# A change to a kernel

A Trainium2 kernel in raw Bass. Each change is traced through the code before it is run; then its result is given, and at the end why.

## The inputs

The reference program's inputs, by name, type and shape:

~~~text
L0_attn_a_x: float32 [4, 1024, 256]
L0_attn_a_q_w: float32 [256, 256]
L0_attn_a_q_b: float32 [256]
L0_attn_a_k_w: float32 [256, 256]
L0_attn_a_k_b: float32 [256]
L0_attn_a_v_w: float32 [256, 256]
L0_attn_a_v_b: float32 [256]
L0_attn_a_o_w: float32 [256, 256]
L0_attn_a_o_b: float32 [256]
L0_attn_b_Wq: float32 [256, 256]
L0_attn_b_bq: float32 [256]
L0_attn_b_Wk: float32 [256, 256]
L0_attn_b_bk: float32 [256]
L0_attn_b_Wv: float32 [256, 256]
L0_attn_b_bv: float32 [256]
L0_attn_b_Wo: float32 [256, 256]
L0_attn_b_bo: float32 [256]
L0_ffn_sw1: float32 [2, 256, 176]
L0_ffn_sb1: float32 [2, 176]
L0_ffn_sw2: float32 [2, 176, 256]
L0_ffn_sb2: float32 [2, 256]
L0_ffn_rw1: float32 [32, 256, 176]
L0_ffn_rb1: float32 [32, 176]
L0_ffn_rw2: float32 [32, 176, 256]
L0_ffn_rb2: float32 [32, 256]
L0_ffn_router_w: float32 [256, 32]
L0_ffn_router_b: float32 [32]
~~~

## The kernel

This version passes the check below. Parts that the changes do not touch are left out, as marked.

~~~python
from contextlib import ExitStack
import numpy as np
import concourse.bass as bass
from concourse import mybir
F32 = mybir.dt.float32
F32R = mybir.dt.float32r
BF16 = mybir.dt.bfloat16
U32 = mybir.dt.uint32
ALU = mybir.AluOpType
ACT = mybir.ActivationFunctionType
AX = mybir.AxisListType
ds = bass.ds
P = 128
B, T, D = 4, 1024, 256
H, HD = 16, 16
NL = 2
NTOK = B * T
NT = NTOK // P
BLK = 512
NBLK = NTOK // BLK
TPB = BLK // P
KD = D // P
EPS = 1e-5
NEG = -(2.0 ** 100)
NE, NSH, TOPK, HID = 32, 2, 6, 176
NCS = 3
HIDS = NCS * P
HC = HID // 2
HB = 97
TT, TJ = 384, 3
NTILE = 96
RW = 320
ID = D + NE
TRASH = TT
REG0 = TRASH + TOPK * P
STRIDE = NTOK + TT
NROWS = REG0 + NE * STRIDE
ROUTE = (("base", NE), ("trash", 8), ("ids", NT))
TABLE = (("lincl", NE * NE), ("thr", 11), ("tau", 1), ("tau_rows", 1))
W1, W2 = KD * HID, 2 * D
W2ROWS = 112
EARLY = 10
UPB = T // BLK
HG = 4
NU = B * H // HG
NQB = T // P
SROWS = 68
NPHASE = 4
ENGINES = 5
def max_jobs():
    jobs = []
    for i in range(NQB):
        first = 0
        if i >= 4:
            jobs += [(i, 0, BLK, [h]) for h in range(HG)]
            first = BLK
        w = (i + 1) * P - first
        per = min(HG, BLK // w)
        jobs += [(i, first, w, list(range(h, min(h + per, HG)))) for h in range(0, HG, per)]
    return jobs
def columns(layout):
    at = 0
    for n, w in layout:
        yield n, at, at + w
        at += w
def route_tasks(u):
    return (8, 3, 3, 1)[u % 4] if u >= 4 else 0
def step_at(u):
    return NJ + 1 + sum(NJ + 3 + route_tasks(v) for v in range(u))
def job_task(u, j):
    return step_at(u - 1) + (j if j < OUT0_AT else j + 1) if u else j
def max_task(u):
    return step_at(u - 1) + NJ + 1 if u else NJ
def out_task(u, qt):
    if qt == 0:
        return step_at(u) + (OUT0_AT if u < NU - 1 else 0)
    return step_at(u) + (NJ + 2 if u < NU - 1 else 1) + route_tasks(u)
def route_task(b, k):
    if b == B - 1:
        return out_task(NU - 1, 1) + 1 + k
    stage = 0 if k < 8 else 1 if k < 11 else 2 if k < 14 else 3
    u = 4 * b + 4 + stage
    return step_at(u) + (NJ + 2 if u < NU - 1 else 1) + k - (0, 8, 11, 14)[stage]
def stack_count(L, turn, r):
    return (L * (6, 5, 5)[r] + turn + 1) * 112
def exp_slots():
    return [(qt, kb, BLK if kb < 4 * qt else BLK - (kb - 4 * qt) * P)
            for qt in range(T // BLK) for kb in range(4 * qt + 4)]
MAX_JOBS = max_jobs()
SLOTS = exp_slots()
NJ, NS = len(MAX_JOBS), len(SLOTS)
MAX_SLOTS = 8
OUT0_AT = NJ * 7 // MAX_SLOTS
LAYER_TASKS = out_task(NU - 1, 1) + 1 + 16
JOB_BANKS = (4, 5, 7)
CHAIN = 205
XB = KD * 2 * BLK
def task_bank(n):
    return JOB_BANKS[n % 3]
PRODUCTS = ((0, 0), (0, 1), (1, 0))
Q_SCALE = HD ** -0.5
def build(nc, a, out):
    qks = nc.dram_tensor("qks_scratch", (2, 2, NU, 64, T), F32, kind="Internal").ap()
    vds = nc.dram_tensor("v_scratch", (NU, P, NQB, HG * 32), F32, kind="Internal").ap()
    xd = nc.dram_tensor("x_scratch", (NTOK, D), F32, kind="Internal").ap()
    xtd = nc.dram_tensor("xT_scratch", (NBLK, P, XB), F32, kind="Internal").ap()
    rows = nc.dram_tensor("expert_rows", (NROWS, RW), F32, kind="Internal").ap()
    acc = [nc.dram_tensor(f"expert_sum{i}", (NTOK + TT, D), F32, kind="Internal").ap() for i in range(2)]
    wsd = nc.dram_tensor("shared_weights_scratch", (P, NCS * 512), F32, kind="Internal").ap()
    tabd = nc.dram_tensor("tile_table_scratch", (P, 2), U32, kind="Internal").ap()
    w2d = nc.dram_tensor("w2_scratch", (NE, W2ROWS, W2), F32, kind="Internal").ap()
    rows_scratch = nc.dram_tensor("rows_scratch", (NL, 2, SROWS - 48, T), F32, kind="Internal").ap()
    ctx = ExitStack()
    with ctx:
        def sb(name, shape, dt):
            return ctx.enter_context(nc.sbuf_tensor(name, shape, dt))
        def sem(name):
            return ctx.enter_context(nc.semaphore(name))
# ... lines 119 to 137 left out
        x = sb("x", [P, NT * D], F32)
        xb = x[:, 0:2048].rearrange("p (r t d) -> p r t d", r=2, t=TPB)
        mT = x[:, 2048:4096].rearrange("p (r k t) -> p r k t", r=2, k=KD)
        lgt = x[:, 3072:3328].rearrange("p (t e) -> p t e", e=NE)
# ... lines 142 to 160 left out
        pexp = work[:, 8192:12288].rearrange("p (r h t) -> p r h t", r=4, h=2)
        xn = work[:, 8192:10240].rearrange("p (r t d) -> p r t d", r=2, t=TPB)
        fqk = work[:, 0:2048].rearrange("p (r f t) -> p r f t", r=2, f=2)
        vst = work[:, 2048:6144].rearrange("p (r t h c) -> p r t h c", r=2, t=TPB, h=H)
        vf = work[:, 6144:8192].rearrange("p (r f t) -> p r f t", r=2, f=2)
        mask32 = work[:, 0:4 * P].rearrange("p (m k) -> p m k", m=4)
# ... lines 167 to 170 left out
        tmp = x[:, 0:1024]
        rowb = [x[:, 4096:6656].rearrange("p (r t w) -> p r t w", r=2, t=TPB)] * (B - 1) + [
            work[:, 3584:6144].rearrange("p (r t w) -> p r t w", r=2, t=TPB)]
        ysum = work[:, 6144:8192].rearrange("p (r t) -> p r t", r=2)
        hbuf = work[:, 8192:9728].rearrange("p (r t) -> p r t", r=3)
# ... lines 176 to 207 left out
        ps = ctx.enter_context(nc.psum_tensor("ps", [P, 8, BLK], F32))
# ... lines 209 to 219 left out
        s_rows = [sem(f"constant_rows_loaded{r}") for r in range(3)]
        s_zero = [sem(f"stack_zeroed{r}") for r in range(3)]
        s_zq = sem("first_query_stack_zeroed")
        s_vl = [sem(f"values_loaded{r}") for r in range(3)]
        s_stk = [sem(f"stack_loaded{r}") for r in range(3)]
        s_st, s_pe, s_pv = sem("scoresT_ready"), sem("exp_done"), sem("values_done")
        s_mj, s_mr = sem("task_ready"), sem("task_done")
        s_neg, s_mrow = sem("neg_max_gathered"), sem("neg_max_rows_loaded")
        s_ov = sem("out_evacuated")
        s_bo, s_bod = sem("merge_bias_loaded"), sem("merge_bias_added")
        s_rtc, s_xst = sem("route_constants_loaded"), sem("x_stored")
        s_xbl, s_xps = sem("x_block_loaded"), sem("x_block_stored")
        s_xnb, s_xts = sem("rows_normalised"), [sem(f"xT_stored{r}") for r in range(2)]
        s_le, s_ee, s_sel, s_ms = (sem("logits_shifted"), sem("logits_exp"), sem("selection_ready"),
                                   sem("selection_counted"))
        s_raw = sem("shared_raw_loaded")
        s_wh, s_wl = sem("shared_hi_done"), sem("shared_lo_done")
        s_m2, s_y0 = sem("chunk_summed"), sem("first_half_summed")
        s_h, s_r, s_hg, s_hi, s_lo = (sem("hidden_ready"), sem("relu_done"),
                                      sem("gated_done"), sem("hidden_hi_done"), sem("hidden_lo_done"))
        s_init, s_b1h = sem("scratch_initialised"), sem("shared_bias_halved")
        s_pos = sem("row_indices_ready")
        s_tab, s_tst, s_tld = sem("tile_table_ready"), sem("tile_table_stored"), sem("tile_table_loaded")
        s_pad, s_tc = sem("pad_rows_stored"), sem("table_constants_loaded")
        s_xsl = [sem(f"shared_xT_loaded{r}") for r in range(2)]
        s_yss = [sem(f"shared_sum_stored{r}") for r in range(2)]
        s_shared = sem("shared_bias_loaded")
        s_ones = sem("bias_rows_set")
        s_disp = [sem(f"rows_dispatched{r}") for r in range(2)]
        s_wr1, s_wr2 = sem("expert_w1_loaded"), sem("expert_w2_loaded")
        s_xr = [sem(f"tile_rows_loaded{r}") for r in range(3)]
        s_ttp, s_txh, s_txl = sem("tile_transposed"), sem("tile_x_hi"), sem("tile_x_lo")
        s_w1, s_w2, s_wp = sem("tile_w1_split"), sem("tile_w2_split"), sem("tile_w_hi")
        s_gsel = sem("tile_gates_ids")
        s_th, s_trl, s_thh, s_thl = (sem("tile_hidden"), sem("tile_relu"), sem("tile_hidden_hi"),
                                     sem("tile_hidden_lo"))
        s_ty, s_tev = sem("tile_out"), sem("tile_gated")
        s_add = [sem(f"tile_added{r}") for r in range(2)]
        s_cl = [sem(f"sums_loaded{q}") for q in range(4)]
        s_ca = [sem(f"sums_added{q}") for q in range(4)]
        s_ye, s_yt, s_ya = sem("out_copied"), sem("outT_ready"), sem("out_added")
        s_out = sem("result_stored")
        block = ctx.enter_context(nc.Block())
        def x_part(blk, k, s):
            return xT[:, ds(blk * XB + (k * 2 + s) * BLK, BLK)]
        def x_parts(blk, s):
            return xT[:, ds(blk * XB, XB)].rearrange("p (k s t) -> p k s t", k=KD, s=2)[:, :, s, :]
        def apart(e):
            e.sem_inc(s_apart, 1)
        def phase_end(e, L, n):
            apart(e)
            e.drain().then_inc(s_phase, 1)
            e.wait_ge(s_phase, (L * NPHASE + n + 1) * ENGINES)
            apart(e)
        @block.sync
        def _(sp):
            xv = x[:, :].rearrange("p (t d) -> p t d", d=D)
            xin = a["x"].rearrange("b (t p) d -> p (b t) d", p=P)
            def load_input(q):
                sp.dma_start(xv[:, 8 * q:8 * q + 8, :], xin[:, 8 * q:8 * q + 8, :]).then_inc(s_x[q], 16)
            def load_sums(q):
                sp.dma_start(xv[:, 8 * q:8 * q + 8, :], acc[0][q * T:(q + 1) * T]
                             .rearrange("(t p) d -> p t d", p=P)).then_inc(s_cl[q], 16)
                sp.dma_start(summ[:, q].rearrange("p (t d) -> p t d", d=D),
                             acc[1][q * T:(q + 1) * T].rearrange("(t p) d -> p t d", p=P)).then_inc(s_cl[q], 16)
# ... lines 285 to 288 left out
            for L in range(NL):
# ... lines 290 to 306 left out
                def store_batch(b):
                    for r in range(2):
# ... lines 309 to 318 left out
                        for u in range(HG):
                            sp.dma_start(
                                vds[b * HG + u, :, r * TPB:(r + 1) * TPB, :],
                                vst[:, r, :, HG * u:HG * u + HG, :].rearrange("p t h c -> p t (h c)")
                            ).then_inc(s_vd[r], 16)
                def load_rows(r):
                    sp.wait_ge(s_zero[r], (L + 1) * (1 if r == 0 else 2))
                    if r == 0:
                        sp.wait_ge(s_zq, L + 1)
                    for o in range(2):
                        sp.dma_start(stack32[48:SROWS, r, o], rows_scratch[L, o].unsqueeze(1)
                                     .broadcast_to([SROWS - 48, HG, T])).then_inc(s_rows[r], 16)
                def load_stack(u, r):
                    for o in range(2):
                        for g, s in enumerate(((0, 0, 1), (0, 1, 0))[o]):
                            sp.dma_start(stack32[16 * g:16 * g + 16, r, o],
                                         qks[o, s, u].rearrange("(h w) t -> w h t", h=HG)).then_inc(s_stk[r], 16)
                    sp.wait_ge(s_rows[r], (L + 1) * 32)
                    sp.dma_start(stack32[66:68, r, 0], rows_scratch[L, 0, 0:2].unsqueeze(1)
                                 .broadcast_to([2, HG, T])).then_inc(s_stk[r], 16)
                def load_values(u, r):
                    sp.dma_start(vreg[:, r], vds[u].rearrange("p t (h c) -> p t h c", h=HG)).then_inc(s_vl[r], 16)
                def load_unit(u, r):
                    sp.wait_ge(s_pv, (L * NU + u - 2) * NS + 2)
                    load_stack(u, r)
                    load_values(u, r)
# ... lines 345 to 356 left out
                TASKS = L * LAYER_TASKS
                def load_neg_max(u):
                    sp.wait_ge(s_mr, TASKS + max_task(u) + 1 + 3)
                    for s in range(2):
                        sp.dma_start(stack32[66 + s:67 + s, u % 3, 0].rearrange("p h t -> p (h t)"),
                                     mhl[:, s, :].bitcast(F32)).then_inc(s_mrow, 16)
                def load_x_blocks(b):
                    for r in range(2):
                        at = (b * 2 + r) * BLK
                        sp.dma_start(xb[:, r], xd[at:at + BLK].rearrange("(t p) d -> p t d", p=P)).then_inc(s_xbl, 16)
                def store_x_blocks(b):
                    sp.wait_ge(s_mr, TASKS + route_task(b, 7) + 1 + 3)
                    apart(sp)
                    for r in range(2):
                        at = (b * 2 + r) * BLK
                        sp.dma_start(acc[0][at:at + BLK].rearrange("(t p) d -> p t d", p=P), xb[:, r]).then_inc(s_xps, 16)
                def store_xT(b, r):
                    sp.wait_ge(s_mr, TASKS + route_task(b, 9 + 3 * r) + 1 + 3)
                    apart(sp)
                    sp.dma_start(xtd[b * 2 + r], xr.rearrange("p k s t -> p (k s t)").bitcast(F32)).then_inc(s_xts[r], 16)
                def load_w1(first, last):
                    sp.dma_start(w1raw[:, first * W1:last * W1].rearrange("p (e n) -> p e n", n=W1),
                                 a["w1r"][first:last].rearrange("e p n -> p e n")).then_inc(s_wr1, 16)
                def load_w2(first, last):
                    sp.dma_start(w2raw[:, first * W2:last * W2].rearrange("p (e n) -> p e n", n=W2),
                                 w2d[first:last].rearrange("e p n -> p e n")).then_inc(s_wr2, 16)
                def load_shared_xT(blk):
                    r = blk % 2
                    if blk >= 2:
                        sp.wait_ge(s_h, (L * NBLK + blk - 2) * NCS + NCS)
                        apart(sp)
                    sp.dma_start(xs[:, r].rearrange("p k s t -> p (k s t)").bitcast(F32), xtd[blk]).then_inc(s_xsl[r], 16)
# ... lines 389 to 441 left out
                def store_shared(blk):
                    r = blk % 2
                    sp.wait_ge(s_ya, (L * NBLK + blk) * 2 + 2 + 1)
                    apart(sp)
                    sp.dma_start(acc[1][blk * BLK:(blk + 1) * BLK].rearrange("(t p) d -> p t d", p=P),
                                 ysum[:, r].rearrange("p (t d) -> p t d", d=D)).then_inc(s_yss[r], 16)
                load_shared_xT(2)
                store_x_blocks(B - 1)
                load_shared_xT(3)
                store_xT(B - 1, 0)
                store_xT(B - 1, 1)
                load_shared_xT(4)
                store_shared(0)
                load_shared_xT(5)
                store_shared(1)
                for r in range(2):
                    sp.wait_ge(s_xts[r], (L + 1) * (B * 16))
                    apart(sp)
                load_shared_xT(6)
                store_shared(2)
                load_shared_xT(7)
                store_shared(3)
                sp.wait_ge(s_tab, L + 1)
                apart(sp)
                sp.dma_start(tabd, tab2).then_inc(s_tst, 16)
                sp.wait_ge(s_tst, (L + 1) * 16)
                apart(sp)
                sp.dma_start(tab.rearrange("o (t c) -> o t c", c=2), tabd.unsqueeze(0)).then_inc(s_tld, 16)
                for blk in range(4, NBLK):
                    store_shared(blk)
                load_w2(24, 27)
                for r in range(2):
                    sp.wait_ge(s_disp[r], (L + 1) * (NBLK // 2 * TPB * TOPK * 16))
                    apart(sp)
                load_w1(EARLY, 17)
                for r in range(2):
                    sp.wait_ge(s_yss[r], (L + 1) * (NBLK // 2 * 16))
                    apart(sp)
                load_w1(17, NE)
                sp.wait_ge(s_pad, (L + 1) * (NE * 16))
                apart(sp)
                sp.wait_ge(s_tld, (L + 1) * 16)
                phase_end(sp, L, 2)
                def load_tile(i, j):
                    t, r, G = i * 6 + j, j % 3, L * NTILE + i * 6 + j
                    e = sp.value_load(tab[0:1, ds(t * 2, 1)], min_val=0, max_val=NE - 1)
                    at = sp.value_load(tab[0:1, ds(t * 2 + 1, 1)], min_val=0, max_val=NROWS - TT)
                    sp.wait_ge(s_ttp, G + 1)
                    apart(sp)
                    sp.wait_ge(s_gsel, G + 1)
                    apart(sp)
                    sp.wait_ge(s_trl, G * 2 + 2)
                    apart(sp)
                    sp.dma_start(xrow[:, r], rows[ds(at, TT), :].rearrange("(p j) w -> p j w", j=TJ)
                                 ).then_inc(s_xr[r], 16)
                    sp.dma_start(b1e[0:HC, r, :], a["b1r"][ds(e, 1)].rearrange("o p c -> p (o c)")
                                 ).then_inc(s_xr[r], 16)
                with sp.Fori(0, NTILE // 6) as i:
                    for j in range(6):
                        load_tile(i, j)
                phase_end(sp, L, 3)
                for r in range(2):
# ... lines 504 to 513 left out
        def _(dve):
# ... lines 515 to 526 left out
            def link(ins):
                chain[0] += 1
                ins.then_inc(s_chain, 1)
            def statistics(tile, tiles):
                for j in range(tiles):
                    last = v.bn_stats(stat[:, ds(tile + j, 1), :].rearrange("p t s -> p (t s)"),
                                      x[:, ds((tile + j) * D, D)])
                return last
# ... lines 535 to 543 left out
            with dve.Fori(0, NL) as L:
                chain[0] = 0
                def linked():
                    dve.wait_ge(s_chain, L * CHAIN + chain[0])
                def row_var(st, sv):
                    me, ve, mo, vo = (st[:, :, s] for s in (1, 2, 4, 5))
                    v.tensor_tensor(sv[:, 0], me, mo, ALU.subtract)
                    v.tensor_tensor(sv[:, 1], me, mo, ALU.add)
                    link(v.tensor_tensor(sv[:, 2], ve, vo, ALU.add))
                    linked()
                    v.tensor_tensor(sv[:, 3], sv[:, 0], sv[:, 0], ALU.mult)
                    link(v.tensor_scalar(sv[:, 4], sv[:, 2], 1.0 / D, EPS, ALU.mult, ALU.add))
                    linked()
                    v.scalar_tensor_tensor(sv[:, 5], sv[:, 3], 0.25, sv[:, 4], ALU.mult, ALU.add).then_inc(s_var, 1)
                def row_scales(k, sv):
                    dve.wait_ge(s_sd, k + 1)
                    link(v.reciprocal(sv[:, 7], sv[:, 6]))
                    linked()
                    link(v.tensor_tensor(sv[:, 7], sv[:, 5], sv[:, 7], ALU.mult))
                    linked()
                    link(v.tensor_tensor(sv[:, 7], sv[:, 6], sv[:, 7], ALU.add))
                    linked()
                    link(v.reciprocal(sv[:, 7], sv[:, 7]))
                    linked()
                    link(v.tensor_scalar(sv[:, 8], sv[:, 7], 2.0, None, ALU.mult))
                    linked()
                    link(v.scalar_tensor_tensor(sv[:, 9], sv[:, 1], -0.5, sv[:, 8], ALU.mult, ALU.mult))
                    linked()
                    apart(dve)
                def normalise_block(blk, r):
                    dve.wait_ge(s_tp, L * NBLK + blk + 1)
                    for j in range(TPB):
                        t = blk * TPB + j
                        last = v.tensor_scalar(xn[:, r, j, :], x[:, ds(t * D, D)], sv[:, 8, ds(t, 1)],
                                               sv[:, 9, ds(t, 1)], ALU.mult, ALU.add)
                    last.then_inc(s_xn, 1)
                def x_lo(blk, r):
                    dve.wait_ge(s_xh, L * NBLK + blk + 1)
                    v.tensor_tensor(x_parts(blk, 1), ps[:, 2 + 2 * r:4 + 2 * r, :], x_parts(blk, 0).bitcast(F32),
                                    ALU.subtract).then_inc(s_xl, 1)
                def input_var(q):
                    dve.wait_ge(s_x[q], 16)
                    dve.wait_ge(s_ca[q], L + 1)
                    apart(dve)
                    link(statistics(8 * q, 8))
                    linked()
                    row_var(stat[:, 8 * q:8 * q + 8, :], sv[:, :, 8 * q:8 * q + 8])
                def input_scales(q):
                    row_scales(L * (2 * B) + q, sv[:, :, 8 * q:8 * q + 8])
# ... lines 593 to 596 left out
                dve.wait_ge(s_wload, (L + 1) * 64)
                v.tensor_scalar(bq4, bqkv[:, 0:2], HD ** -0.5, None, ALU.mult)
                link(v.tensor_copy(wqkv[:, :, :, 0, :], wraw))
                linked()
# ... lines 601 to 608 left out
                def qkv_block(b, r, ahead):
# ... lines 610 to 624 left out
                    for f in range(2):
                        last = v.tensor_copy(vst[:, r, :, 8 * f:8 * f + 8, 0:HD],
                                             ps[:, 6 + f, :].rearrange("p (t h c) -> p t h c", t=TPB, h=8))
                    last.then_inc(s_vs, 1)
                    if r == 0 and b < B - 2:
# ... lines 630 to 639 left out
                TASKS = L * LAYER_TASKS
                def max_job(u, j):
                    i, first, w, heads = MAX_JOBS[j]
                    n = job_task(u, j)
                    dve.wait_ge(s_mj, TASKS + n + 1)
                    cols = mpart[:, 0 if first or i < 4 else 1, :].rearrange("p (h q) -> p h q", h=HG)
                    v.tensor_reduce(cols[:, heads[0]:heads[0] + len(heads), i],
                                    ps[:, task_bank(n), 0:w * len(heads)].rearrange("p (h k) -> p h k", k=w),
                                    AX.X, ALU.max, negate=True).then_inc(s_mr, 1)
# ... lines 649 to 661 left out
                def normalise(u, qt):
                    n = out_task(u, qt)
                    dve.wait_ge(s_mj, TASKS + n + 1)
                    o = ps[:, task_bank(n), :].rearrange("p (q h c) -> p q h c", q=4, h=HG)
                    rd = rden[:, qt].rearrange("p (q h) -> p q h", q=4)
                    link(v.reciprocal(rd, o[:, :, :, HD]))
                    linked()
                    at = (u >> 1) * (NQB * P) + (u & 1) * (P // 2) + qt * (4 * P)
                    v.tensor_tensor(
                        work[:, at:at + 4 * P].rearrange("p (q c) -> p q c", q=4)[:, :, 0:P // 2]
                        .rearrange("p q (h c) -> p q h c", h=HG),
                        o[:, :, :, 0:HD], rd.unsqueeze(3).broadcast_to([P, 4, HG, HD]), ALU.mult).then_inc(s_mr, 1)
                def merge_batch(b):
                    def transposed(r, k):
                        n = route_task(b, 2 * r + k)
                        dve.wait_ge(s_mj, TASKS + n + 1)
                        v.tensor_copy(mT[:, r, k, :], ps[:, task_bank(n), :]).then_inc(s_mr, 1)
                    def product(r, h):
                        n = route_task(b, 4 + 2 * r + h)
                        dve.wait_ge(s_mj, TASKS + n + 1)
                        half = xb[:, r, 2 * h:2 * h + 2, :].rearrange("p t d -> p (t d)")
                        v.tensor_tensor(half, ps[:, task_bank(n), :], half, ALU.add).then_inc(s_mr, 1)
                    for r in range(2):
                        for k in range(KD):
                            transposed(r, k)
                    dve.wait_ge(s_xbl, (L * NBLK + b * 2 + 2) * 16)
                    for r in range(2):
                        for h in range(2):
                            product(r, h)
                    dve.wait_ge(s_mr, TASKS + route_task(b, 7) + 1 + 3)
                    for r in range(2):
                        for j in range(TPB):
                            last = v.bn_stats(statb[:, r * TPB + j, :], xb[:, r, j, :])
                    link(last)
                    linked()
                    row_var(statb, svb)
                def batch_scales(b):
                    row_scales(L * (2 * B) + B + b, svb)
                def normalise_rows(b, r):
                    if 0 < b < B - 1:
                        dve.wait_ge(s_disp[r], (L * B + b) * (TPB * TOPK * 16))
                        apart(dve)
                    for j in range(TPB):
                        t = r * TPB + j
                        last = v.tensor_scalar(rowb[b][:, r, j, 0:D], xb[:, r, j, :], svb[:, 8, t:t + 1],
                                               svb[:, 9, t:t + 1], ALU.mult, ALU.add)
                    last.then_inc(s_xnb, 1)
                def router_input(b, r):
                    if b or r:
                        q = 1 - r
                        dve.wait_ge(s_xts[q], (L * B + b + r) * 16)
                        apart(dve)
                    for k in range(KD):
                        n = route_task(b, 8 + 3 * r + k)
                        dve.wait_ge(s_mj, TASKS + n + 1)
                        link(v.tensor_copy(xr[:, k, 0, :], ps[:, task_bank(n), :]))
                        linked()
                        v.tensor_tensor(xr[:, k, 1, :], ps[:, task_bank(n), :], xr[:, k, 0, :].bitcast(F32),
                                        ALU.subtract).then_inc(s_mr, 1)
                def logits(b, r):
                    n = route_task(b, 10 + 3 * r)
                    dve.wait_ge(s_mj, TASKS + n + 1)
                    v.tensor_tensor(lgt[:, r * TPB:(r + 1) * TPB, :],
                                    ps[:, task_bank(n), 0:TPB * NE].rearrange("p (t e) -> p t e", e=NE),
                                    rb.unsqueeze(1).broadcast_to([P, TPB, NE]), ALU.add).then_inc(s_mr, 1)
                def shift_logits(b):
                    dve.wait_ge(s_mr, TASKS + route_task(b, 13) + 1 + 3)
                    link(v.tensor_reduce(mx8, lgt, AX.X, ALU.max))
                    linked()
                    v.tensor_tensor(lgt, lgt, mx8.unsqueeze(2).broadcast_to([P, 8, NE]),
                                    ALU.subtract).then_inc(s_le, 1)
                def select(b):
# ... lines 734 to 746 left out
                    linked()
                    link(v.memset(top[:, :, TOPK:8], -1.0))
                    linked()
                    apart(dve)
                    for t in range(8):
                        last = v.match_replace(rep[:, t, :], top[:, t, :], prb[:, t, :], 0.0)
                    link(last)
                    linked()
                    link(v.tensor_tensor(lgt, prb[:, :, 0:NE], rep[:, :, 0:NE], ALU.subtract))
                    linked()
                    link(v.tensor_reduce(sm8, lgt, AX.X, ALU.add))
                    linked()
                    link(v.reciprocal(sm8, sm8))
                    linked()
                    link(v.tensor_tensor(lgt, lgt, sm8.unsqueeze(2).broadcast_to([P, 8, NE]), ALU.mult))
                    linked()
                    v.tensor_scalar(sel, lgt, 0.0, None, ALU.is_gt).then_inc(s_sel, 1)
                    v.tensor_copy(cand[:, :, NE:NE + 8], trash.unsqueeze(1).broadcast_to([P, 8, 8]))
                def place_rows(b):
                    n = route_task(b, 14)
                    dve.wait_ge(s_mj, TASKS + n + 1)
                    v.tensor_tensor(cand[:, :, 0:NE], ps[:, task_bank(n), 0:8 * NE].rearrange("p (t e) -> p t e", e=NE),
                                    base.unsqueeze(1).broadcast_to([P, 8, NE]), ALU.add).then_inc(s_mr, 1)
                    dve.wait_ge(s_mr, TASKS + n + 1 + 3)
                    link(v.scalar_tensor_tensor(cand[:, :, 0:NE], lgt, 0.0, cand[:, :, 0:NE], ALU.is_gt, ALU.mult))
                    linked()
                    apart(dve)
                    for t in range(8):
                        last = v.max(top[:, t, :], cand[:, t, :])
                    link(last)
                    linked()
                    if 0 < b < B - 1:
                        for r in range(2):
                            dve.wait_ge(s_disp[r], (L * B + b) * (TPB * TOPK * 16))
                            apart(dve)
                    v.tensor_copy(posu[b], top.rearrange("p t e -> p (t e)"))
                    for r in range(2):
                        v.tensor_copy(rowb[b][:, r, :, D:D + NE], lgt[:, r * TPB:(r + 1) * TPB, :])
                        last = v.tensor_copy(rowb[b][:, r, :, ID], ids[:, (b * 2 + r) * TPB:(b * 2 + r + 1) * TPB])
                    last.then_inc(s_pos, 1)
                    if b == 0:
                        link(v.tensor_reduce(msum, sel.rearrange("p t e -> p e t"), AX.X, ALU.add))
                        linked()
                    else:
                        link(v.tensor_reduce(msumt, sel.rearrange("p t e -> p e t"), AX.X, ALU.add))
                        linked()
                        link(v.tensor_tensor(msum, msum, msumt, ALU.add))
                        linked()
                    v.tensor_copy(msumb, msum).then_inc(s_ms, 1)
                def route_step(u):
                    b, stage = u // 4 - 1, u % 4
                    if b < 0:
                        return
                    if stage == 0:
                        merge_batch(b)
                    elif stage == 1:
                        batch_scales(b)
                        normalise_rows(b, 0)
                        router_input(b, 0)
                        logits(b, 0)
                    elif stage == 2:
                        normalise_rows(b, 1)
                        router_input(b, 1)
# ... lines 810 to 814 left out
                def weights_hi(c):
                    if c == 0:
                        dve.wait_ge(s_raw, (L + 1) * 16)
                        dve.wait_ge(s_pv, (L * NU + NU - 2) * NS + NS + 2)
                    v.tensor_copy(w1s[:, c, :, 0, :], raw[:, c, 0:256].rearrange("p (k n) -> p k n", k=KD))
                    v.tensor_copy(w2s[:, c, 0, :], raw[:, c, 256:512]).then_inc(s_wh, 1)
# ... lines 821 to 837 left out
                dve.wait_ge(s_shared, (L + 1) * 16)
                v.tensor_scalar(b1h, b1, 1.0 / NSH, None, ALU.mult).then_inc(s_b1h, 1)
                route_step(NU - 1)
                normalise(NU - 1, 1)
# ... lines 842 to 859 left out
                def tile_table_rows():
                    v.tensor_scalar(le_e, c_e, tau, None, ALU.is_le)
                    link(v.tensor_tensor(st_e, c_e, m_e, ALU.subtract))
                    linked()
                    v.tensor_reduce(tabf[:, 0:1], le_e, AX.X, ALU.add)
                    v.tensor_scalar(c_e, st_e, tau, None, ALU.is_le)
                    link(v.scalar_tensor_tensor(m_e, st_e, float(TT), rend, ALU.mult, ALU.add))
                    linked()
                    v.tensor_scalar(tab2[:, 0:1], tabf[:, 0:1], float(NE - 1), None, ALU.min)
                    v.tensor_tensor(in_e, c_e, le_e, ALU.subtract)
                    link(v.tensor_scalar(m_e, m_e, tau_rows, None, ALU.add))
                    linked()
                    link(v.tensor_tensor(m_e, m_e, in_e, ALU.mult))
# ... lines 873 to 876 left out
                def hidden_split(blk, c):
                    q = (L * NBLK + blk) * NCS + c
                    dve.wait_ge(s_r, q + 1 + 2)
                    dve.wait_ge(s_m2, q + 1)
                    v.tensor_copy(hsp[:, c, 0, :], hbuf[:, c, :]).then_inc(s_hi, 1)
                    dve.wait_ge(s_hi, q + 1)
                    v.tensor_tensor(hsp[:, c, 1, :], hbuf[:, c, :], hsp[:, c, 0, :].bitcast(F32),
                                    ALU.subtract).then_inc(s_lo, 1)
                def out_copy(blk, f):
                    r = blk % 2
                    if blk >= 2 and f == 0:
                        dve.wait_ge(s_yss[r], (L * (NBLK // 2) + blk // 2) * 16)
                        apart(dve)
                    dve.wait_ge(s_yt, (L * NBLK + blk) * 2 + f + 1 + 1)
                    v.tensor_copy(ysum[:, r, f * BLK:f * BLK + BLK], ps[:, 6, :]).then_inc(s_ya, 1)
                def shared_step(k):
                    for c in range(NCS):
                        if k < NBLK - 1:
                            hidden_split(k + 1, c)
                        if k and c < 2:
                            out_copy(k - 1, c)
# ... lines 898 to 956 left out
                def tile_w2(e, i, j):
                    i, j = (i + 1, 0) if j == 6 else (i, j)
                    r3, G = j % 3, L * NTILE + i * 6 + j
                    dve.wait_ge(s_ty, G * 3 + 3)
                    apart(dve)
                    v.tensor_copy(w2e[0:HB, r3, 0, :], w2raw[0:HB, ds(e * W2, W2)]).then_inc(s_wp, 1)
                    dve.wait_ge(s_wp, G * 2 + 2)
                    apart(dve)
                    v.tensor_tensor(w2e[0:HB, r3, 1, :], w2raw[0:HB, ds(e * W2, W2)],
                                    w2e[0:HB, r3, 0, :].bitcast(F32), ALU.subtract).then_inc(s_w2, 1)
                def tile_back(i, j):
                    r, G = j % 2, L * NTILE + i * 6 + j
                    dve.wait_ge(s_thh, G + 1)
                    apart(dve)
                    v.tensor_tensor(he[0:HC, r, 1, :], hf[0:HC, r].rearrange("p c t -> p (c t)"),
                                    he[0:HC, r, 0, :].bitcast(F32), ALU.subtract).then_inc(s_thl, 1)
                def tile_step(i, j):
                    e = tile_front(i, j + 1)
                    tile_back(i, j)
                    tile_w2(e, i, j + 1)
# ... lines 977 to 992 left out
        def _(act):
# ... lines 994 to 1001 left out
            with act.Fori(0, NL) as L:
                def root(k, sv):
                    act.wait_ge(s_var, k + 1)
                    c.activation(sv[:, 6], sv[:, 5], ACT.Sqrt).then_inc(s_sd, 1)
                def x_hi(blk, r):
                    act.wait_ge(s_tp, L * NBLK + blk + 1 + 2)
                    c.activation(x_parts(blk, 0), ps[:, 2 + 2 * r:4 + 2 * r, :], ACT.Copy).then_inc(s_xh, 1)
# ... lines 1009 to 1036 left out
                TASKS = L * LAYER_TASKS
                def evacuate(u, qt):
                    act.wait_ge(s_pv, (L * NU + u) * NS + (4, NS)[qt] + 2)
                    if u or qt:
                        act.wait_ge(s_mj, TASKS + out_task(u - 1 + qt, 1 - qt) + 1)
                    c.activation(osb[:, :], ps[:, 6, :], ACT.Copy).then_inc(s_ov, 1)
                def router_exp(b):
                    act.wait_ge(s_le, L * B + b + 1)
                    c.activation(rep[:, :, 0:NE], lgt, ACT.Exp).then_inc(s_ee, 1)
                def step(u):
                    U = L * NU + u
# ... lines 1048 to 1063 left out
                def relu(blk, c):
                    Q = (L * NBLK + blk) * NCS + c
                    act.wait_ge(s_h, Q + 1)
                    act.wait_ge(s_lo, Q + 1)
                    apart(act)
                    c_ = (blk * NCS + c) % 2
                    nc.scalar.activation(hbuf[:, c, :], ps[:, c_, :], ACT.Relu, bias=b1h[:, c:c + 1],
                                         scale=1.0 / NSH).then_inc(s_r, 1)
                def copy_out(blk):
                    Y = L * NBLK + blk
                    act.wait_ge(s_yt, Y * 2 + 1)
                    for f in range(KD):
                        if f == 0:
                            act.wait_ge(s_y0, Y + 1)
                        else:
                            act.wait_ge(s_m2, Y * NCS + NCS + 3)
                        c.activation(ysb[:, f], ps[:, 2 + f, :], ACT.Copy).then_inc(s_ye, 1)
# ... lines 1081 to 1092 left out
                def tile_x_hi(i, j):
                    i, j = (i + 1, 0) if j == 6 else (i, j)
                    r, G = j % 2, L * NTILE + i * 6 + j
                    act.wait_ge(s_ttp, G + 1 + 3)
                    act.wait_ge(s_th, G * 2 + 2)
                    apart(act)
                    c.activation(xe[:, r, 0, :].rearrange("p (k t) -> p k t", k=KD), ps[:, 0:2, 0:TT],
                                 ACT.Copy).then_inc(s_txh, 1)
# ... lines 1101 to 1115 left out
                def tile_gate(i, j):
                    i, j = (i - 1, 5) if j == -1 else (i, j)
                    r3, G = j % 3, L * NTILE + i * 6 + j
                    act.wait_ge(s_gsel, G + 1 + 3)
                    if not (isinstance(i, int) and i * 6 + j < 3):
                        act.wait_ge(s_add[(j + 1) % 2], (L * (NTILE // 2) + i * 3 + (j - 1) // 2) * 48)
                        apart(act)
                    for k in range(TJ):
                        act.wait_ge(s_ty, G * 3 + k + 1 + 6)
                        apart(act)
                        c.activation(ye[:, r3, k, :], ps[:, 4 + k, 0:D], ACT.Copy,
                                     scale=gsel[:, j, k:k + 1]).then_inc(s_tev, 1)
                def tile_step(i, j, first=False, last=False):
                    if not last:
                        tile_x_hi(i, j + 1)
                    tile_relu(i, j)
                    if not first:
                        tile_gate(i, j - 1)
# ... lines 1134 to 1144 left out
        def _(pool):
# ... lines 1146 to 1152 left out
            with pool.Fori(0, NL) as L:
                def qk_lo(b, r):
                    for m in range(2):
                        for f in range(2):
                            pool.wait_ge(s_ph, (L * NBLK + b * 2 + r) * 4 + m * 2 + f + 1)
                            p.tensor_tensor(qkst[:, r, m, 1, f], fqk[:, m, f], qkst[:, r, m, 0, f].bitcast(F32),
                                            ALU.subtract).then_inc(s_pl, 1)
                with pool.Fori(0, B - 1) as b:
                    for r in range(2):
                        qk_lo(b, r)
                pool.wait_ge(s_pj, (L * NBLK + 4) * 6)
                pool.wait_ge(s_pl, (L * NBLK + 6) * 4 + 4)
                apart(pool)
                p.memset(stack32[64:P, 0, 1], 0.0).then_inc(s_zero[0], 1)
                pool.wait_ge(s_zero[0], L + 1)
                for r in range(2):
                    qk_lo(B - 1, r)
                phase_end(pool, L, 0)
                for r in (1, 2):
                    if r == 2:
                        for s in range(2):
                            pool.wait_ge(s_pd[s], (L * B + B) * 64 + 64)
                        apart(pool)
                    for o in range(2):
                        p.memset(stack32[64:P, r, o], 0.0).then_inc(s_zero[r], 1)
                pool.wait_ge(s_bo, L * 16 + 16)
                pool.wait_ge(s_zero[2], (L + 1) * 2)
                apart(pool)
                with pool.Fori(0, NT) as t:
                    xt = x[:, ds(t * D, D)]
                    p.tensor_tensor(xt, xt, bo, ALU.add).then_inc(s_bod, 1)
                def dispatch(b):
                    pool.wait_ge(s_pos, L * B + b + 1)
                    apart(pool)
                    for t in range(2 * TPB):
                        for k in range(TOPK):
                            pool.indirect_dma_start(
                                rows, bass.IndirectOffsetOnAxis(ap=posu[b][:, t * 8 + k:t * 8 + k + 1], axis=0),
                                rowb[b][:, t // TPB, t % TPB, :], None).then_inc(s_disp[t // TPB], 16)
                for b in range(B - 2):
                    dispatch(b)
                for c in range(NCS):
                    pool.wait_ge(s_wh, L * NCS + c + 1)
                    p.tensor_tensor(w1s[:, c, :, 1, :], raw[:, c, 0:256].rearrange("p (k n) -> p k n", k=KD),
                                    w1s[:, c, :, 0, :].bitcast(F32), ALU.subtract)
                    p.tensor_tensor(w2s[:, c, 1, :], raw[:, c, 256:512], w2s[:, c, 0, :].bitcast(F32),
                                    ALU.subtract).then_inc(s_wl, 1)
                phase_end(pool, L, 1)
                dispatch(B - 2)
                dispatch(B - 1)
                phase_end(pool, L, 2)
                p.memset(he[64:P].bitcast(F32).rearrange("p r s n -> p (r s n)"), 0.0).then_inc(s_ones, 1)
                pool.wait_ge(s_ones, L * 2 + 1)
                apart(pool)
                p.memset(he[96:HB, :, 0, :].bitcast(F32), 1.0).then_inc(s_ones, 1)
                def tile_add(i, j):
                    r, r3, G = j % 2, j % 3, L * NTILE + i * 6 + j
                    pool.wait_ge(s_gsel, G + 1 + 3)
                    if not (isinstance(i, int) and i * 6 + j < 2):
                        pool.wait_ge(s_add[r], (L * (NTILE // 2) + i * 3 + j // 2) * 48)
                        apart(pool)
                    for k in range(TJ):
                        pool.wait_ge(s_tev, G * 3 + k + 1 + 6)
                        apart(pool)
                        pool.indirect_dma_start(
                            acc[r], bass.IndirectOffsetOnAxis(ap=idx[:, j, k:k + 1], axis=0),
                            ye[:, r3, k, :], None, compute_op=ALU.add).then_inc(s_add[r], 16)
                for j in range(6):
                    tile_add(0, j)
# ... lines 1222 to 1230 left out
        def _(pe):
# ... lines 1232 to 1241 left out
            with pe.Fori(0, NL) as L:
                def transpose_x(blk, r):
                    pe.wait_ge(s_xn, L * NBLK + blk + 1)
                    pe.wait_ge(s_xl, L * NBLK + blk + 1)
                    for f in range(KD):
                        for j in range(TPB):
                            last = tr(ps[:, 2 + 2 * r + f, j * P:j * P + P], xn[:, r, j, f * P:f * P + P], ident[:, :])
                    last.then_inc(s_tp, 1)
                def qkv_block(b, r, ahead):
# ... lines 1251 to 1267 left out
                    for f in range(2):
                        for j in range(TPB):
                            last = tr(ps[:, 6 + f, j * P:j * P + P], vf[:, r, f, j * P:j * P + P], ident[:, :])
                    last.then_inc(s_vt, 1)
# ... lines 1272 to 1280 left out
                TASKS = L * LAYER_TASKS
                def task_free(n):
                    pe.wait_ge(s_mr, TASKS + n + 1)
# ... lines 1284 to 1323 left out
                def transpose_out(u, qt):
                    n = out_task(u, qt)
                    pe.wait_ge(s_ov, (L * NU + u) * 2 + qt + 1 + 1)
                    task_free(n)
                    for j in range(4):
                        last = tr(ps[:, task_bank(n), j * P:j * P + P], osb[:, j * P:j * P + P], ident[:, :])
                    last.then_inc(s_mj, 1)
                def transpose_max(u):
                    n = max_task(u)
                    pe.wait_ge(s_neg, L * NU + u + 1)
                    task_free(n)
                    apart(pe)
                    tr(ps[0:32, task_bank(n), 0:P], mneg, ident[:, :]).then_inc(s_mj, 1)
                def first_scores(u):
                    pe.wait_ge(s_mrow, (L * NU + u + 1) * 32)
                    for half in range(2):
                        scores(L * NU + u, u % 3, 0, half)
                def merge_transpose(b, r):
                    pe.wait_ge(s_mr, TASKS + out_task(4 * b + 3, 1) + 1 + 3)
                    for k in range(KD):
                        n = route_task(b, 2 * r + k)
                        task_free(n)
                        apart(pe)
                        for j in range(TPB):
                            last = tr(ps[:, task_bank(n), j * P:j * P + P], attn[:, b * KD + k, TPB * r + j, :],
                                      ident[:, :])
                        last.then_inc(s_mj, 1)
# ... lines 1351 to 1363 left out
                def router_input(b, r):
                    pe.wait_ge(s_xnb, L * NBLK + b * 2 + r + 1)
                    for k in range(KD):
                        n = route_task(b, 8 + 3 * r + k)
                        task_free(n)
                        apart(pe)
                        for j in range(TPB):
                            last = tr(ps[:, task_bank(n), j * P:j * P + P], rowb[b][:, r, j, k * P:k * P + P], ident[:, :])
                        last.then_inc(s_mj, 1)
                def logits(b, r):
                    n = route_task(b, 10 + 3 * r)
                    pe.wait_ge(s_mr, TASKS + route_task(b, 9 + 3 * r) + 1 + 3)
                    task_free(n)
                    for j in range(TPB):
                        for e, (ws, xp) in enumerate(PRODUCTS):
                            for k in range(KD):
                                last = mm(ps[:, task_bank(n), j * NE:j * NE + NE], xr[:, k, xp, j * P:j * P + P],
                                          rws[:, ws, k, :], start=j == 0 and e == 0 and k == 0,
                                          stop=e == 2 and k == KD - 1, skip_group_check=True)
                    last.then_inc(s_mj, 1)
# ... lines 1384 to 1408 left out
                        def next_job(job):
                            if job < until:
                                max_job(u + 1, job)
                                return job + 1
                            return job
# ... lines 1414 to 1455 left out
                def hidden(blk, c):
                    Q = (L * NBLK + blk) * NCS + c
                    if c == 0:
                        pe.wait_ge(s_xsl[blk % 2], (L * (NBLK // 2) + blk // 2 + 1) * 16)
                    pe.wait_ge(s_r, Q + 1)
                    apart(pe)
                    for e, (ws, xp) in enumerate(PRODUCTS):
                        for k in range(KD):
                            last = mm(ps[:, (blk * NCS + c) % 2, :], w1s[:, c, k, ws, :], xs[:, blk % 2, k, xp, :],
                                      start=e == 0 and k == 0, stop=e == 2 and k == KD - 1)
                    last.then_inc(s_h, 1)
                def summed(blk, c):
                    Y = L * NBLK + blk
# ... lines 1469 to 1478 left out
                def transpose_shared(blk, f):
                    Y = L * NBLK + blk
                    pe.wait_ge(s_ye, (Y + 1) * KD + KD)
                    pe.wait_ge(s_ya, Y * 2 + f + 1)
                    for j in range(2):
                        for k in range(KD):
                            last = tr(ps[:, 6, (j * KD + k) * P:(j * KD + k) * P + P],
                                      ysb[:, k, (2 * f + j) * P:(2 * f + j) * P + P], ident[:, :])
                    last.then_inc(s_yt, 1)
                def shared_part(k, c):
                    if k < NBLK - 1:
                        hidden(k + 1, c)
                    summed(k, c)
                    if k and c < 2:
                        transpose_shared(k - 1, c)
# ... lines 1494 to 1527 left out
                def tile_transpose(i, j):
                    i, j = (i + 1, 0) if j == 6 else (i, j)
                    r3, G = j % 3, L * NTILE + i * 6 + j
                    pe.wait_ge(s_xr[r3], (L * (NTILE // 3) + i * 2 + j // 3 + 1) * 32)
                    pe.wait_ge(s_txl, G + 1)
                    apart(pe)
                    for k in range(KD):
                        for n in range(TJ):
                            last = tr(ps[:, k, n * P:n * P + P], xrow[:, r3, n, k * P:k * P + P], ident[:, :])
                    last.then_inc(s_ttp, 1)
# ... lines 1538 to 1568 left out
                def tile_step(i, j, first=False, last=False):
                    if not last:
                        tile_transpose(i, j + 1)
                    tile_hidden(i, j)
                    if not first:
                        tile_out(i, j - 1)
# ... lines 1575 to 1584 left out
_SHAPES = dict(
# ... lines 1586 to 1590 left out
def arrays(i):
# ... lines 1592 to 1601 left out
    r["bo"] = np.stack([i[A + "o_b"], i[Bp + "bo"]])
    r["rw"], r["rb"] = i[F + "router_w"], i[F + "router_b"][None]
    w1 = np.zeros((D, HIDS), f)
    w2 = np.zeros((HIDS, D), f)
# ... lines 1606 to 1619 left out
    r["b1r"] = i[F + "rb1"].reshape(NE, 2, HC).transpose(0, 2, 1)
    e, p = np.arange(NE), np.arange(P)[:, None]
    cols = dict(lincl=(e[None, :] <= e[:, None]).reshape(1, NE * NE), base=(REG0 + TT + e * STRIDE)[None],
                thr=(TT * np.arange(11))[None], tau=p, tau_rows=-TT * (p + 1),
                trash=np.concatenate([TRASH + np.arange(TOPK) * P + p, np.zeros((P, 2))], 1), ids=np.arange(NT) * P + p)
    for name, layout in (("route", ROUTE), ("table", TABLE)):
        r[name] = np.concatenate([np.broadcast_to(cols[n], (P, w)) for n, w in layout], 1).astype(f)
# ... lines 1627 to 1636 left out
    r["ident"] = np.eye(P, dtype=f)
    q, k = np.arange(P)[:, None], np.arange(P)[None, :]
    r["masks"] = np.stack([np.where(k > q, NEG, 0.0), np.where(q > k, NEG, 0.0), q < k, np.ones((P, P))]).astype(f)
    return {k: np.ascontiguousarray(v) for k, v in r.items()}
def kernel(**inputs):
    import concourse.bacc as _bacc
    from concourse.bass_utils import run_bass_kernel_spmd as _run
    nc = _bacc.Bacc("TRN2", target_bir_lowering=False, num_devices=1)
    laid = arrays(inputs)
    aps = {k: nc.dram_tensor(f"in_{k}", shape, F32, kind="ExternalInput").ap()
           for k, shape in _SHAPES.items()}
    out = nc.dram_tensor("out_0", (B, T, D), F32, kind="ExternalOutput").ap()
    build(nc, aps, out)
    r = _run(nc, [{f"in_{k}": laid[k] for k in _SHAPES}], core_ids=[0])
    return r.results[0]["out_0"]
~~~

## The check

Each version is built for the chip and then run in the instruction-level simulator with its race detector on. The run must end, and the outputs must be finite and agree with the reference within bounds. A version can fail by a data race, a semaphore race, a deadlock, NaN or inf, wrong values, a read of memory that it has not written, or a refusal by the build. The simulator fills memory that was never written with NaN and refuses most reads of bytes that still belong to an earlier tile. The race detector takes semaphore waits and drains, with what follows from them, as order. Queue order serves between TensorE's matmuls and transposes, except in the row-tile case below; on another engine it does not order a compute instruction's write after an earlier compute instruction's read, whatever the distance. It also counts as data races, when nothing orders them, two engines on one PSUM bank and 32-partition quadrant, reads included; two matmuls from different row tiles of one tiling mode into one bank and quadrant; and two Pool instructions in which different Q7 cores both read or both write the same 16 partitions, the cores being counted from each operand's start partition. A wait on an engine's compute instruction covers its earlier compute instructions. Most reads of SBUF or PSUM bytes last written under another tensor's name are refused, padding included.

## Change 1, to the kernel above

~~~diff
--- before.py
+++ after.py
@@ -40,6 +40,8 @@
 W1, W2 = KD * HID, 2 * D
 W2ROWS = 112
 EARLY = 10
+AHEAD = 3
+PER = TPB * TOPK // AHEAD
 UPB = T // BLK
 HG = 4
 NU = B * H // HG
@@ -245,7 +247,7 @@
         s_yss = [sem(f"shared_sum_stored{r}") for r in range(2)]
         s_shared = sem("shared_bias_loaded")
         s_ones = sem("bias_rows_set")
-        s_disp = [sem(f"rows_dispatched{r}") for r in range(2)]
+        s_disp = [[sem(f"rows_dispatched{r}{c}") for c in range(AHEAD)] for r in range(2)]
         s_wr1, s_wr2 = sem("expert_w1_loaded"), sem("expert_w2_loaded")
         s_xr = [sem(f"tile_rows_loaded{r}") for r in range(3)]
         s_ttp, s_txh, s_txl = sem("tile_transposed"), sem("tile_x_hi"), sem("tile_x_lo")
@@ -471,8 +473,9 @@
                     store_shared(blk)
                 load_w2(24, 27)
                 for r in range(2):
-                    sp.wait_ge(s_disp[r], (L + 1) * (NBLK // 2 * TPB * TOPK * 16))
-                    apart(sp)
+                    for c in range(AHEAD):
+                        sp.wait_ge(s_disp[r][c], (L + 1) * (NBLK // 2 * PER * 16))
+                        apart(sp)
                 load_w1(EARLY, 17)
                 for r in range(2):
                     sp.wait_ge(s_yss[r], (L + 1) * (NBLK // 2 * 16))
@@ -699,8 +702,9 @@
                     row_scales(L * (2 * B) + B + b, svb)
                 def normalise_rows(b, r):
                     if 0 < b < B - 1:
-                        dve.wait_ge(s_disp[r], (L * B + b) * (TPB * TOPK * 16))
-                        apart(dve)
+                        for c in range(AHEAD):
+                            dve.wait_ge(s_disp[r][c], (L * B + b) * (PER * 16))
+                            apart(dve)
                     for j in range(TPB):
                         t = r * TPB + j
                         last = v.tensor_scalar(rowb[b][:, r, j, 0:D], xb[:, r, j, :], svb[:, 8, t:t + 1],
@@ -777,8 +781,9 @@
                     linked()
                     if 0 < b < B - 1:
                         for r in range(2):
-                            dve.wait_ge(s_disp[r], (L * B + b) * (TPB * TOPK * 16))
-                            apart(dve)
+                            for c in range(AHEAD):
+                                dve.wait_ge(s_disp[r][c], (L * B + b) * (PER * 16))
+                                apart(dve)
                     v.tensor_copy(posu[b], top.rearrange("p t e -> p (t e)"))
                     for r in range(2):
                         v.tensor_copy(rowb[b][:, r, :, D:D + NE], lgt[:, r * TPB:(r + 1) * TPB, :])
@@ -1183,12 +1188,20 @@
                     p.tensor_tensor(xt, xt, bo, ALU.add).then_inc(s_bod, 1)
                 def dispatch(b):
                     pool.wait_ge(s_pos, L * B + b + 1)
+                    if b:
+                        for c in range(AHEAD):
+                            pool.wait_ge(s_disp[1][c], (L * B + b) * (PER * 16))
                     apart(pool)
                     for t in range(2 * TPB):
                         for k in range(TOPK):
+                            n = t * TOPK + k
+                            if n >= AHEAD:
+                                r, m = divmod(n - AHEAD, TPB * TOPK)
+                                pool.wait_ge(s_disp[r][m % AHEAD], ((L * B + b) * PER + m // AHEAD + 1) * 16)
+                                apart(pool)
                             pool.indirect_dma_start(
                                 rows, bass.IndirectOffsetOnAxis(ap=posu[b][:, t * 8 + k:t * 8 + k + 1], axis=0),
-                                rowb[b][:, t // TPB, t % TPB, :], None).then_inc(s_disp[t // TPB], 16)
+                                rowb[b][:, t // TPB, t % TPB, :], None).then_inc(s_disp[t // TPB][n % AHEAD], 16)
                 for b in range(B - 2):
                     dispatch(b)
                 for c in range(NCS):
~~~

### Trace

1. The hunks, in order.
 - Constants: `AHEAD = 3`, `PER = TPB * TOPK // AHEAD` = 4*6//3 = 8.
 - `s_disp` turns from two semaphores into a 2 by 3 list, indexed `[r][c]`.
 - SP: the end-of-layer wait before `load_w1(EARLY, 17)` becomes six waits at `(L + 1) * (NBLK // 2 * PER * 16)`.
 - DVE `normalise_rows`: three waits per `r` guard the rewrite of `rowb[b]`.
 - DVE `place_rows`: six waits guard `posu[b]` and the gate columns of `rowb[b]`.
 - Pool `dispatch`: a start wait on `s_disp[1][c]` if `b`, a wait before each DMA from n = 3 on, and the increment moves to `s_disp[t // TPB][n % AHEAD]`.
 No buffer, PSUM bank, shape or operand changes.

2. Names and build. `TPB` and `TOPK` are assigned above `PER`. 24 divides by 3, so nothing is lost in the integer division. The six semaphore names `rows_dispatched00` to `rows_dispatched12` are distinct. Four more semaphores are held; the printed `sem(...)` declarations come to roughly 92 before the change, and lines 209 to 219 are left out. The Trainium skill's overview gives 256 per NeuronCore, of which some are reserved, so the eleven unseen lines would have to hold many to make this matter. Every printed use of `s_disp` now has two indices.

3. Increments per semaphore. In `dispatch(b)`, n = t*6 + k runs 0 to 47. `t // TPB` is 0 for n = 0..23 and 1 for n = 24..47. As 24 is a multiple of 3, each residue n % 3 occurs eight times in each half. Each `s_disp[r][c]` therefore rises by 8*16 = 128 per batch and by 512 per layer (B = 4). SP waits for (L+1)*(4*8*16) = 512 at L = 0 and 1024 at L = 1: exact totals.

4. Does the wait before DMA n name DMA n-3?
 - n = 3: `divmod(0, 24)` = (0, 0), so `s_disp[0][0]` >= ((L*4+b)*8+1)*16. DMA 0 raised that one first. At L = 0, b = 0 that is 16.
 - n = 5: m = 2, `s_disp[0][2]` >= 16, from DMA 2.
 - n = 23: m = 20, `s_disp[0][2]` >= (6+1)*16 = 112. DMA 20 is its seventh (2, 5, 8, 11, 14, 17, 20). Correct.
 - n = 24: m = 21, r = 0, `s_disp[0][0]` >= 128, DMA 21 being the eighth. DMA 24 then raises `s_disp[1][0]`.
 - n = 26: m = 23, `s_disp[0][2]` >= 128.
 - n = 27: divmod(24, 24) = (1, 0), `s_disp[1][0]` >= 16, DMA 24.
 - n = 47: m = 20, r = 1, `s_disp[1][2]` >= 112, DMA 44.
 Every threshold belongs to a DMA already issued, so no wait needs a later instruction on its own queue.

5. Can two DMAs in flight share one semaphore, so that a partial count meets a wait? The Trainium skill's DMA page warns that two transfers in flight on one semaphore can satisfy a wait before the first has landed, because each semaphore step comes from several engines. Within a half, DMA n uses the semaphore of n-3, and the wait just before n demands n-3's full multiple of 16. At n = 24..26 the semaphore switches to `s_disp[1]`, where the batch has issued nothing yet. One transfer per semaphore holds inside a batch.

6. Across batches. At the end of batch b-1, DMAs 45, 46 and 47 (on `s_disp[1][0..2]`) are not awaited by a per-DMA wait. The next batch begins with `pool.wait_ge(s_disp[1][c], (L * B + b) * (PER * 16))`: for L = 0, b = 1 this is 128, eight full transfers each. For `s_disp[0][c]`, the waits at n = 24..26 of batch b-1 have already seen 128. So n = 0, 1, 2 of batch b start with all six semaphores settled. The same holds for `dispatch(B - 2)` after `phase_end(pool, L, 1)`: b = 2, threshold 256.

7. Batch 0 of layer 1 skips the start wait through `if b`. Is `s_disp[1]` settled there? SP waits for 512 on all six before its `phase_end(sp, L, 2)`, and Pool passes its own `phase_end(pool, L, 2)` only when all five engines have arrived. Pool's increments for L = 1 come afterwards. The order stands, and SP's wait cannot be met by layer 1's increments.

8. DVE's guards. For b = 1, `normalise_rows(1, r)` waits for 128 on each of three semaphores, the whole of batch 0's half r, before writing `rowb[1]`, the same x columns as `rowb[0]`. Could batch 1's increments meet this wait instead? `dispatch(1)` starts on `s_pos` >= L*B+2, which DVE raises in `place_rows(1)`, after these waits. For b = 2 the value is 256, by the same argument. In `place_rows` all six are awaited before `posu[b]` and `rowb[b]` are written. b = 3 uses the `work` slice for its rows; DVE does not wait there, and the diff leaves that condition as it was. The left-out declaration of `posu` hides its layout; indexing and guard conditions are unchanged.

9. Deadlock? Pool now stalls inside `dispatch`, delaying `s_wl` and its arrival at phase ends. What it waits for are completions of DMAs already issued, which need nothing further from DVE, SP or PE. DVE's wait for batch 0 needs Pool to get through `dispatch(0)`, which needs `s_pos` = L*B+1, raised by `place_rows(0)` earlier in DVE's program. `dispatch(1)`'s start wait depends on batch 0's DMAs only. The wait graph has no cycle.

10. Neighbours on Pool. Start waits come in a row (`s_pos`, then three), then `apart(pool)`; consecutive waits before one `apart` also stand before the bias loop (`s_bo`, `s_zero[2]`). Each per-DMA wait has its own `apart`, the form `tile_add` uses. Adds to `s_apart` are 45 per batch plus a few on SP and DVE, some 400 over both layers, against thousands from the tile loops; no printed line waits on it. The thresholds are expressions in `L`, a form DVE already uses per link in `linked()`.

11. Memory order. The scatters' reads of `posu[b]` and `rowb[b]` follow `s_pos` as before; the writes to `rows` are a subset of the earlier overlaps, since at most three are now outstanding. No read moves ahead of its writer. SP's reads of `rows` in `load_tile` still follow SP's full wait and phase 2's end.

12. Weighing. No fault emerged. The riskiest new point is reuse of `s_disp[1][c]` across batches with the last three transfers unawaited; the `if b` wait closes it for b = 1..3, and SP's wait with the phase barrier for b = 0 of layer 1. The remaining risk is a left-out use of `s_disp` or the unseen semaphore count. The forecast is a pass.

Verdict before the run: it passes the check (chance of passing: 88 in 100).

### Result

The version passed the check. It also gave the right result on a Trainium2 chip.

## Why change 1 passed

A near version failed with a semaphore race:

~~~text
SemaphoreRace: Pool (I-12675) waits for semaphore $185 rows_dispatched0 >= 16, which can be met by Pool (I-12661) (incremented it to 16) and also by Pool (I-12667) (incremented it to 48): on hardware the wait may pass after either.
~~~

From that version to this one (the hunks that bear on the fault; 2 others are left out):

~~~diff
--- before.py
+++ after.py
@@ -42,4 +42,5 @@
 EARLY = 10
 AHEAD = 3
+PER = TPB * TOPK // AHEAD
 UPB = T // BLK
 HG = 4
@@ -247,5 +248,5 @@
         s_shared = sem("shared_bias_loaded")
         s_ones = sem("bias_rows_set")
-        s_disp = [sem(f"rows_dispatched{r}") for r in range(2)]
+        s_disp = [[sem(f"rows_dispatched{r}{c}") for c in range(AHEAD)] for r in range(2)]
         s_wr1, s_wr2 = sem("expert_w1_loaded"), sem("expert_w2_loaded")
         s_xr = [sem(f"tile_rows_loaded{r}") for r in range(3)]
@@ -779,6 +782,7 @@
                     if 0 < b < B - 1:
                         for r in range(2):
-                            dve.wait_ge(s_disp[r], (L * B + b) * (TPB * TOPK * 16))
-                            apart(dve)
+                            for c in range(AHEAD):
+                                dve.wait_ge(s_disp[r][c], (L * B + b) * (PER * 16))
+                                apart(dve)
                     v.tensor_copy(posu[b], top.rearrange("p t e -> p (t e)"))
                     for r in range(2):
@@ -1185,15 +1189,18 @@
                 def dispatch(b):
                     pool.wait_ge(s_pos, L * B + b + 1)
+                    if b:
+                        for c in range(AHEAD):
+                            pool.wait_ge(s_disp[1][c], (L * B + b) * (PER * 16))
                     apart(pool)
                     for t in range(2 * TPB):
                         for k in range(TOPK):
-                            n = t * TOPK + k - AHEAD
-                            if n >= 0:
-                                r = n // (TPB * TOPK)
-                                pool.wait_ge(s_disp[r], ((L * B + b) * (TPB * TOPK) + n - r * (TPB * TOPK) + 1) * 16)
+                            n = t * TOPK + k
+                            if n >= AHEAD:
+                                r, m = divmod(n - AHEAD, TPB * TOPK)
+                                pool.wait_ge(s_disp[r][m % AHEAD], ((L * B + b) * PER + m // AHEAD + 1) * 16)
                                 apart(pool)
                             pool.indirect_dma_start(
                                 rows, bass.IndirectOffsetOnAxis(ap=posu[b][:, t * 8 + k:t * 8 + k + 1], axis=0),
-                                rowb[b][:, t // TPB, t % TPB, :], None).then_inc(s_disp[t // TPB], 16)
+                                rowb[b][:, t // TPB, t % TPB, :], None).then_inc(s_disp[t // TPB][n % AHEAD], 16)
                 for b in range(B - 2):
                     dispatch(b)
~~~

Up to three scatters are outstanding on Pool, and queue order says nothing about which lands first. The break would be two of them raising one semaphore while Pool waits on it for a count that leaves one of them out.

The near version did that. All of a half's scatters raised one `s_disp[r]`, so just before DMA 3 (where that version's own `n` is 0) the wait for 16 stood after three issued DMAs. The message says `rows_dispatched0 >= 16` can be met by I-12661, which made it 16, and by I-12667, which made it 48: likely DMAs 0 and 2.

`.then_inc(s_disp[t // TPB][n % AHEAD], 16)` removes this. Within a half, DMA n raises the semaphore of DMA n-3, and the wait just before n demands n-3's full count: `s_disp[0][0]` >= 16 at n = 3, `s_disp[0][2]` >= 112 at n = 23.

Between batches, DMAs 45 to 47 stay unawaited on `s_disp[1]`. For b = 1 and 2 DVE's waits before `s_pos` cover them; at b = 3 `place_rows` skips those, and `if b:` with `pool.wait_ge(s_disp[1][c], (L * B + b) * (PER * 16))`, 384 at L = 0, does it.

Rule: one semaphore per transfer in flight, from the Trainium skill's DMA page. The race detector asks less: a transfer's increment that a wait did not count must be ordered after the wait or after the increments that it counted.

The trace in hindsight. Steps 4, 5 and 6 decided it: each threshold names DMA n-3 (n = 47: `s_disp[1][2]` >= 112, from DMA 44), each semaphore carries one transfer in flight, and the start wait settles the last three. Recounted, 48 DMAs per batch give eight per semaphore and half, 128 per batch, 512 per layer. Step 6 did not single out b = 3, the only batch where the start wait is alone.

The result settles step 2's open semaphore count, which rested on left-out lines 209 to 219, and step 12's doubt about an unseen use of `s_disp`. The chip run is separate evidence from the simulator pass.

To carry over. When a wait is added that paces DMAs by a partial count, check that each transfer on its semaphore that the wait does not count is ordered after the wait or after the transfers that it counts, including across the seam between one batch's last transfers and the next batch's first.
